# A change to a kernel

A Trainium2 kernel in raw Bass. Each change is traced through the code before it is run; then its result is given, and at the end why.

## The inputs

From the reference program:

~~~python
kernel_name = 'mk_gps_d1_gnn_r8_9b73bc'
~~~

The reference program's inputs, by name, type and shape:

~~~text
x: float32 [1250, 512]
src: int32 [21250]
dst: int32 [21250]
L0_gnn_gate_W: float32 [512, 4]
L0_gnn_gate_b: float32 [4]
L0_gnn_Wl: float32 [4, 2, 512, 512]
L0_gnn_bl: float32 [4, 2, 512]
L0_gnn_Wr: float32 [4, 2, 512, 512]
L0_mix_w_qkv: float32 [512, 1536]
L0_mix_w_out: float32 [512, 512]
L0_mix_b_out: float32 [512]
L0_ffn_gate_w: float32 [16, 512]
L0_ffn_expert_bias: float32 [16]
L0_ffn_shared_gate_up: float32 [1024, 512]
L0_ffn_shared_down: float32 [512, 512]
L0_ffn_expert_gate_up: float32 [16, 1024, 512]
L0_ffn_expert_down: float32 [16, 512, 512]
~~~

## The kernel

This version passes the check below. Parts that the changes do not touch are left out, as marked.

~~~python
import math
from contextlib import ExitStack
import concourse.bass as bass
from concourse import mybir
from concourse.alu_op_type import AluOpType as ALU
F32, F32R, BF16 = mybir.dt.float32, mybir.dt.float32r, mybir.dt.bfloat16
I16, I32, U32 = mybir.dt.int16, mybir.dt.int32, mybir.dt.uint32
ACT = mybir.ActivationFunctionType
AX = mybir.AxisListType
P = 128
N, D, E = 1250, 512, 21250
NT = math.ceil(N / P)
NP = NT * P
LAST = N - (NT - 1) * P
KD = D // P
# ... lines 16 to 31 left out
GE = 4
GSEL = 2
GTILES = (GSEL * N + GE * P) // P
# ... lines 35 to 37 left out
K2 = 2 * KD
# ... lines 39 to 54 left out
def program(nc, x, src, dst, gate_w, gate_b, wl, bl, wr, w_qkv, w_out, b_out, ffn_gate, ffn_bias,
# ... lines 56 to 60 left out
    size = {F32: 4, F32R: 4, BF16: 2, I16: 2, I32: 4, U32: 4}
    place = [0]
    def here(name, shape, dtype):
        n = size[dtype]
        for s in shape[1:]:
            n *= s
        t = at(name, shape, dtype, place[0])
        place[0] += (n + 31) // 32 * 32
        assert base + place[0] <= nc.sbuf_usable_end, (name, place[0])
        return t
# ... lines 71 to 112 left out
    idx8 = here("idx8", [P, NT, 8], U32)
# ... lines 114 to 143 left out
    agt = [here(f"agt{s}", [P, KD, P], F32R) for s in "HL"]
    owt = [here(f"owt{s}", [P, KD, P], F32R) for s in "HL"]
    assert place[0] <= R0
    GL = at("GL", [P, NT, D], F32R, X0 + NT * D * 4)
    XN_H = at("XN_H", [P, NT, D], F32R, R0)
    place[0] = R0
    GH = here("GH", [P, NT, D], F32R)
    AXT = here("AXT", [P, KD, NP], F32)
    W1R = at("W1R", [P, K2, D], F32, place[0] + K2 * D * 4)
    W1 = [here(f"W1{s}", [P, K2, D], F32R) for s in "HL"]
    W20 = place[0]
    W2R = at("W2R", [P, K2, D], F32, place[0] + K2 * D * 4)
    W2 = [here(f"W2{s}", [P, K2, D], F32R) for s in "HL"]
    tr = [here(f"tr{i}", [P, D], F32) for i in range(2)]
# ... lines 158 to 170 stand in the diff
    upper4 = here("upper4", [P, P], F32)
    ones4 = here("ones4", [P, P], F32)
    cnt4 = here("cnt4", [P, 6, GE], F32)
    cnt4_i = here("cnt4_i", [P, GE], I32)
    rank4 = here("rank4", [P, NT, GE], F32)
    tmp4 = here("tmp4", [P, NT, GE], F32)
    astage = [here(f"astage{i}", [P, AROW], F32) for i in range(2)]
    assert place[0] <= W20 + 2 * K2 * D * 4
    place[0] = X0 + NT * D * 4
    GUW = [here(f"GUW{s}", [P, 2, KD, GU], F32R) for s in "HL"]
    DNW = [here(f"DNW{s}", [P, 2, KD, D], F32R) for s in "HL"]
    raw = here("raw", [P, WB, D], F32)
    xg = here("xg", [P, ROW], F32)
# ... lines 184 to 189 left out
    meta = here("meta", [P, 2, 2], F32)
    y_gate = here("y_gate", [P, 1], F32)
    y_tok = here("y_tok", [P, 1], U32)
# ... lines 193 to 205 left out
    f8i = here("f8i", [P, NT, 8], U32)
# ... lines 207 to 210 left out
    pref = here("pref", [P, NT, NE], F32)
    tmp16 = here("tmp16", [P, NT, NE], F32)
    gsel = here("gsel", [P, TOPK, NT], F32)
    gsum = here("gsum", [P, 2, NT], F32)
    sl = here("sl", [P, TOPK, NT], F32)
    sl_u = here("sl_u", [P, TOPK, NT], U32)
    cnt = here("cnt", [P, 6, NE], F32)
    cnt_i = here("cnt_i", [P, NE], I32)
    live = here("live", [P, 4, NE], F32)
    io16p = here("io16p", [P, NE], F32)
    which = here("which", [P, 2, NE, NE], F32)
    upper = here("upper", [P, P], F32)
    ones2 = here("ones2", [P, P], F32)
# ... lines 224 to 230 stand in the diff
    ready = {n: sem(n) for n in (
        "x_zero", "edge_fill", "edge_in", "wqkv_in", "small_in", "consts", "chain", "pool_chain",
        "edge_keys", "edge_pe", "edge_bounds", "bounds_out", "xn_done", "var_done", "std_done",
        "xt_pe", "xt_done", "lg_pe", "ex_max", "ex_exp",
        "q_pe", "q_exp", "q_done", "k_pe", "k_exp", "k_done", "v_pe", "v_done", "kv_pe", "kv_done",
        "at_pe", "den_pe", "den_done", "at_factor", "at_whole", "at_h", "at_done", "wo_h", "wo_l", "o_pe", "o_done", "mix_setup",
        "hot_ready", "lhot_ready", "long_pe", "long_done", "at_ready", "win_pe", "win_done",
        "bias_added", "xn_h", "xn_l", "conv_done", "conv_l", "ag_low_pe", "ag_pe", "ag_inv", "ag_scaled", "ag_tpe", "ag_done",
        "gm_made", "gm_sel", "gm_rank", "gm_slots", "gs_fill", "gs_put", "gs_in",
        "ar_pe", "ar_h", "ar_d", "ar_made", "x_out", "w1_in", "w2_in", "w1_h", "w1_l", "w2_h", "w2_l", "b1_in", "b2_in",
        "hs_h", "hs_l", "l1_pe", "t_done", "gh_done", "gl_done",
        "ar_in", "ow_in", "cv_pe", "cv_h", "cv_d", "cv_l", "ag2_pe", "ag2_s", "agt_pe", "agt_h", "agt_l",
        "owt_pe", "owt_h", "owt_l", "pr_pe", "ep_read", "ep_done", "meta_ok", "g_chain", "g_idx", "y2_added",
# ... lines 244 to 252 left out
    S = ready
# ... lines 254 to 256 left out
    def wait_first(eng, name, value):
        eng.wait_ge(S[name], value)
        eng.sem_inc(S["waited"], 1)
    def tiles_of(eng, e):
        s = eng.value_load(gn_i[0:1, e:e + 1], min_val=e, max_val=GTILES - GE + e)
        n = eng.value_load(gn_i[0:1, GE + e:GE + e + 1], min_val=1, max_val=NT)
        return s, n
    def tiles_made(eng):
        s, n = tiles_of(eng, GE - 1)
        return eng.snap(s + n, min_val=GE, max_val=GTILES)
    def tile_counter(eng, name):
        count = eng.alloc_register(name)
        eng.reg_mov(count, 0)
        return count
    def tiles_before(eng, count, e):
        return eng.snap(count, min_val=e, max_val=GTILES - GE + e)
    def chosen_tiles(eng, count, e, n, tile, between=lambda: None):
        tile(tiles_before(eng, count, e), True)
        eng.reg_add(count, count, 1)
        between()
        with eng.If(n > 1):
            with eng.Fori(1, n):
                tile(eng.snap(count, min_val=e + 1, max_val=GTILES - GE + e), False)
                eng.reg_add(count, count, 1)
    def counts_banks():
        return [(B[5][:, :], 0, 4), (B[6][:, :], 4, 4), (B[7][:, 0:2 * P], 8, 2)]
    def routed_tile(eng, count):
        eng.reg_add(count, count, 1)
        return eng.snap(count, min_val=1, max_val=ROUTED + 1)
    def bank4(b):
        return B[b][:, :].rearrange("p (k n) -> p k n", k=KD)
# ... lines 288 to 307 left out
    def _(sp):
# ... lines 309 to 326 left out
        for t in range(NT, TILES + 1, per):
            n = min(per, TILES + 1 - t)
            sp.dma_start(slots[t * P:(t + n) * P, :].rearrange("(t p) c -> p t c", p=P),
                         fill[:, :].unsqueeze(1).to_broadcast([P, n, ROW])).then_inc(S["f_filled"], 16)
# ... lines 331 to 334 left out
            for k, t in ((0, wr), (KD, wl)):
                sp.dma_start(W1R[:, k:k + KD, :], t[e, 0].rearrange("(k p) n -> p k n", p=P)).then_inc(S["w1_in"], 16)
        def second_weights(e):
            for k, t in ((0, wr), (KD, wl)):
                sp.dma_start(W2R[:, k:k + KD, :], t[e, 1].rearrange("(k p) n -> p k n", p=P)).then_inc(S["w2_in"], 16)
        def row_bias(dest, e, m, name):
            sp.dma_start(dest[:, :], bl[e, m, :].partition_broadcast(P)).then_inc(S[name], 16)
        sp.wait_ge(S["o_pe"], NT)
        first_weights(0)
        sp.wait_ge(S["o_done"], NT)
        sp.dma_start(out[0:(NT - 1) * P, :].rearrange("(t p) d -> p t d", p=P), X[:, 0:NT - 1, :]).then_inc(S["x_out"], 16)
        sp.dma_start(out[(NT - 1) * P:N, :], X[0:LAST, NT - 1, :]).then_inc(S["x_out"], 16)
# ... lines 347 to 353 stand in the diff
            sp.dma_start(counts[i * P:(i + 1) * P, :], astage[i % 2][:, :]).then_inc(t_out[i % 2], 16)
        sp.wait_ge(S["gs_put"], 16 * NT * GSEL)
        sp.dma_start(gs[:, :, :], chosen_ids.rearrange("(t p) c -> p t c", p=P)).then_inc(S["gs_in"], 16)
# ... lines 357 to 362 stand in the diff
                        for t in t_out:
# ... lines 364 to 370 stand in the diff
                        wait_first(sp, "ep_read", s + 1)
                        row_bias(b2, e, 1, "b2_in")
            sp.wait_ge(S["l1_pe"], (e + 1) * NT)
            if e + 1 < GE:
                first_weights(e + 1)
                row_bias(b1, e + 1, 0, "b1_in")
        for r in range(WB // RB):
            w = sh_gu[r * RB * P:(r + 1) * RB * P, :] if r < 2 else sh_dn
            sp.dma_start(raw[:, r * RB:(r + 1) * RB, :], w.rearrange("(q p) d -> p q d", p=P)).then_inc(raw_in[r], 16)
        made = tiles_made(sp)
        wait_first(sp, "pr_pe", made)
        sp.dma_start(fg_raw[:, :], ffn_gate).then_inc(S["f_small"], 16)
# ... lines 383 to 388 stand in the diff
                         out[t0 * P:(t0 + X_TILES) * P, :].rearrange("(t p) d -> p t d", p=P)).then_inc(x_in[t0 // X_TILES], 16)
        sp.wait_ge(S["x_zero"], 2)
        sp.dma_start(X[0:LAST, NT - 1, :], out[(NT - 1) * P:N, :]).then_inc(x_in[-1], 16)
        def expert_at(j):
            return sp.value_load(nt_i[0:1, bass.ds(LIVE_OF + j, 1)], min_val=0, max_val=NE - 1)
        def raw_blocks(e, r):
            w = ex_gu[bass.ds(e, 1), r * RB * P:(r + 1) * RB * P, :] if r < 2 else ex_dn[bass.ds(e, 1)]
            sp.dma_start(raw[:, r * RB:(r + 1) * RB, :], w.rearrange("o (q p) d -> p (o q) d", p=P)).then_inc(raw_in[r], 16)
        tile_no = sp.alloc_register("sp_tile")
        sp.reg_mov(tile_no, NT - 1)
        def next_rows():
            g = sp.snap(tile_no, min_val=NT - 1, max_val=TILES - 1)
# ... lines 401 to 431 left out
    def _(pool):
        done = [0]
        def link(ins):
            done[0] += 1
            ins.then_inc(S["pool_chain"], 1)
            pool.wait_ge(S["pool_chain"], done[0])
# ... lines 438 to 444 left out
        link(pool.affine_select(out=ident[:, :], in_=ident[:, :], compare_op=ALU.not_equal, fill=1.0,
                                base=0, pattern=[[-1, P]], channel_multiplier=1))
        link(pool.memset(valid[:, :], 1.0))
        link(pool.affine_select(out=valid[:, :], in_=valid[:, :], compare_op=ALU.is_ge, fill=0.0,
                                base=N - 1, pattern=[[-P, NT]], channel_multiplier=-1))
# ... lines 450 to 471 left out
        link(pool.affine_select(out=heads[:, :, :], in_=heads[:, :, :], compare_op=ALU.is_ge, fill=0.0,
                                base=0, pattern=[[P, HP], [1, P]], channel_multiplier=-P // 2))
        link(pool.affine_select(out=heads[:, :, :], in_=heads[:, :, :], compare_op=ALU.is_ge, fill=0.0,
                                base=P // 2 - 1, pattern=[[-P, HP], [-1, P]], channel_multiplier=P // 2))
        pool.wait_ge(S["bounds_out"], 1)
        for h in range(HP):
            last = pool.tensor_copy(V[:, :, h, P:P + 1], valid[:, :].unsqueeze(2))
# ... lines 479 to 482 left out
        pool.tensor_tensor(X[:, :, :], X[:, :, :], bo[:, :].unsqueeze(1).to_broadcast([P, NT, D]), ALU.add)\
            .then_inc(S["bias_added"], 1)
        for i in range(NT):
            pool.wait_ge(S["xn_h"], i + 1)
            pool.tensor_tensor(XN_L[:, i, :], XN[:, i, :], XN_H[:, i, :].bitcast(F32), ALU.subtract).then_inc(S["xn_l"], 1)
# ... lines 488 to 490 left out
        pool.iota(padid[:, :], pattern=[[0, 16]], base=N, channel_multiplier=1)
        pool.memset(ones4[:, :], 1.0)
        pool.memset(yg[:, :], 0.0)
        link(pool.memset(upper4[:, :], 1.0))
        link(pool.affine_select(out=upper4[:, :], in_=upper4[:, :], compare_op=ALU.is_gt, fill=0.0,
                                base=0, pattern=[[1, P]], channel_multiplier=-1))
# ... lines 497 to 499 left out
        for i in range(NT):
            r = P if i < NT - 1 else LAST
            for k in range(GSEL):
                pool.indirect_dma_start(
                    out=chosen_ids, out_offset=bass.IndirectOffsetOnAxis(ap=sl4_u[0:r, k, i:i + 1], axis=0),
                    in_=nid[0:r, i, :], in_offset=None).then_inc(S["gs_put"], 16)
        pool.wait_ge(S["f_filled"], 16 * (1 + math.ceil((TILES + 1 - NT) / 8)))
        pool.indirect_dma_start(
            out=out, out_offset=bass.IndirectOffsetOnAxis(ap=padid[:, 0:1], axis=0),
            in_=yg[:, :], in_offset=None, compute_op=ALU.add).then_inc(S["y2_added"], 16)
        def take(which, g):
            pool.tensor_copy(idx[which][:, :], gs[:, bass.ds(g, 1), 0]).then_inc(S["g_idx"], 1)
        def row_counts():
            pool.indirect_dma_start(
                out=arow[:, :], out_offset=None, in_=counts,
                in_offset=bass.IndirectOffsetOnAxis(ap=idx[0][:, 0:1], axis=0)).then_inc(S["ar_in"], 16)
# ... lines 516 to 519 left out
        take(0, 0)
        pool.wait_ge(S["g_idx"], 1)
        row_counts()
        def add_chosen(g, taken):
            wait_first(pool, "ep_done", g + 1)
            take(2, g)
            wait_first(pool, "g_idx", taken)
            pool.indirect_dma_start(
                out=out, out_offset=bass.IndirectOffsetOnAxis(ap=idx[2][:, 0:1], axis=0),
                in_=yg[:, :], in_offset=None, compute_op=ALU.add).then_inc(S["y2_added"], 16)
        def own_rows(g, taken, stored=None):
            wait_first(pool, "owt_pe", g + 1)
            take(1, g)
            if stored is not None:
                for t in t_out:
                    pool.wait_ge(t, stored)
            wait_first(pool, "g_idx", taken)
            pool.indirect_dma_start(
# ... lines 538 to 564 stand in the diff
        for t in x_in:
            pool.wait_ge(t, 32)
        link(pool.memset(XR[:, :, D:ROW], 0.0))
        pool.memset(XR[:, :, GCOL + TOPK:GCOL + TOPK + 1], 1.0)
        pool.iota(XR[:, :, SCOL + TOPK], pattern=[[P, NT]], base=0, channel_multiplier=1, **imprecise)
        link(pool.iota(XR[:, :, TCOL], pattern=[[P, NT]], base=0, channel_multiplier=1, **imprecise))
        pool.sem_inc(S["f_consts"], 1)
        pool.iota(io16[:, :], pattern=[[1, NE]], base=0, channel_multiplier=0, **imprecise)
        pool.iota(io16p[:, :], pattern=[[1, NE]], base=1, channel_multiplier=0, **imprecise)
        pool.iota(slot[:, :], pattern=[[0, 1]], base=0, channel_multiplier=1, **imprecise)
        pool.memset(ones2[:, :], 1.0)
        link(pool.memset(upper[:, :], 1.0))
        link(pool.affine_select(out=upper[:, :], in_=upper[:, :], compare_op=ALU.is_gt, fill=0.0,
# ... lines 578 to 580 left out
        pool.iota(meta[:, :, 1], pattern=[[0, 2]], base=DUMP, channel_multiplier=1, **imprecise)
        pool.memset(nt_i[:, 0:1], NT)
        link(pool.memset(meta[:, :, 0], 0.0))
# ... lines 584 to 622 left out
    def _(act):
# ... lines 624 to 689 left out
        def counts_high(g):
            act.wait_ge(S["cv_pe"], g + 1)
            for bank, a, n in counts_banks()[0:2]:
                last = act.activation(conv[:, a:a + n, :], bank.rearrange("p (a n) -> p a n", n=P), ACT.Copy)
            last.then_inc(S["cv_h"], 1)
# ... lines 695 to 712 left out
            act.wait_ge(S["ag_pe"], i + 1)
            act.wait_ge(S["ag_inv"], i + 1)
            if i >= 2:
                act.wait_ge(S["ag_tpe"], i - 1)
            act.activation(tr[i % 2][:, :], B[3 + i % 2][:, :], ACT.Copy, scale=inv_nat[:, i:i + 1]).then_inc(S["ag_scaled"], 1)
            if i + 2 < NT:
                act.activation(aconv[i % 2][:, :, :], AT[:, :, cols(i + 2)], ACT.Copy).then_inc(S["conv_done"], 1)
        act.sem_inc(S["ag2_s"], 1)
        act.wait_ge(S["gm_slots"], 1)
        def own_high(g):
            act.wait_ge(S["owt_pe"], g + 2)
            act.activation(owt[0][:, :, :], bank4(4), ACT.Relu).then_inc(S["owt_h"], 1)
        def chosen_tile(g, first):
# ... lines 726 to 741 stand in the diff
                u = e * NT + i
                if u + 2 < GE * NT:
# ... lines 744 to 749 stand in the diff
                    counts_high(0)
            _, n = tiles_of(act, e)
            def next_weights():
# ... lines 753 to 758 stand in the diff
            act.activation(dest, bank4(PREP_BANKS[q % PRING]), ACT.Copy).then_inc(S["prep_h"], 1)
        act.wait_ge(S["var_done"], 2)
        act.activation(rstd[:, 1, :], rstd[:, 0, :], ACT.Sqrt).then_inc(S["std_done"], 1)
        act.preload_act_table(ACT.Sigmoid)
        def logits_out(i):
            act.wait_ge(S["f_lg"], i + 1)
            act.activation(lgT[:, cols(i)], B[5][0:NE, 0:P], ACT.Copy).then_inc(S["f_lgdone"], 1)
        for i in range(NT):
            act.wait_ge(S["xt_pe"], NT + i + 1)
            act.activation(xft[i % 2][:, :, :], bank4(i % 2), ACT.Copy).then_inc(S["xt_done"], 1)
            if i >= 1:
                logits_out(i - 1)
        logits_out(NT - 1)
        act.wait_ge(S["xt_tpe"], 1)
        act.activation(xt[0][:, :, :], bank4(2), ACT.Copy).then_inc(S["xt_h"], 1)
# ... lines 774 to 776 left out
        def xt_high(n):
            act.wait_ge(S["xt_tpe"], n)
            act.activation(xt[0][:, :, :], bank4(2), ACT.Copy).then_inc(S["xt_h"], 1)
# ... lines 780 to 787 left out
        def tile(e, first, shared_next=None):
            g = act.snap(tile_no, min_val=0, max_val=TILES - 1)
            par = (e + 1) & 1 if first else None
            def blocks(*qs):
                for q in qs if first else ():
# ... lines 793 to 797 left out
                    act.activation(dest.rearrange("p o k n -> p (o k) n"), bank4(PREP_BANKS[q % PRING]),
# ... lines 799 to 807 left out
            act.activation(ht[0][:, :, :], bank4(2), ACT.Copy).then_inc(S["ht_h"], 1)
# ... lines 809 to 813 left out
    def _(dve):
        done = [0]
        def link(ins):
            done[0] += 1
            ins.then_inc(S["chain"], 1)
            dve.wait_ge(S["chain"], done[0])
        def normalise(dest, round):
# ... lines 821 to 832 left out
            link(dve.tensor_tensor(rstd[:, 3, :], rstd[:, 2, :], rstd[:, 2, :], ALU.mult))
            link(dve.tensor_tensor(rstd[:, 3, :], rstd[:, 3, :], rstd[:, 0, :], ALU.mult))
            link(dve.tensor_scalar(rstd[:, 3, :], rstd[:, 3, :], -0.5, 1.5, ALU.mult, ALU.add))
            link(dve.tensor_tensor(rstd[:, 3, :], rstd[:, 3, :], rstd[:, 2, :], ALU.mult))
            for i in range(NT):
                dve.tensor_scalar(dest[:, i, 0:D], X[:, i, :], mv[:, i, 0:1], rstd[:, 3, i:i + 1],
                                  ALU.subtract, ALU.mult).then_inc(S["xn_done"], 1)
# ... lines 840 to 846 left out
        link(dve.scalar_tensor_tensor(e_f[:, :, 3, :], e_f[:, :, 2, :], float(KEY), e_f[:, :, 0, :],
                                      op0=ALU.mult, op1=ALU.add))
# ... lines 849 to 860 left out
        link(dve.scalar_tensor_tensor(ok[:, 2, :], ok[:, 0, :], win[:, 1:2], ok[:, 2, :], op0=ALU.is_lt, op1=ALU.mult))
        link(dve.tensor_tensor(ok[:, 0, :], ok[:, 2, :], it_t[:, 0, :], ALU.mult))
        link(dve.tensor_tensor(ok[:, 1, :], ok[:, 2, :], it_t[:, 1, :], ALU.mult))
        link(dve.tensor_reduce(lohi[:, 0:2], ok[:, 0:2, :], AX.X, ALU.max))
        link(dve.tensor_scalar(lohi[:, 2:3], lohi[:, 1:2], -1.0, 256.0, ALU.mult, ALU.add))
# ... lines 866 to 871 left out
        link(dve.tensor_tensor(row_d[:, :], row_f[:, 2 * NW:3 * NW], row_f[:, NW:2 * NW], ALU.subtract))
# ... lines 873 to 878 left out
        link(dve.tensor_tensor(lg[:, :, 0:GE], B[6][:, 0:NT * GE].rearrange("p (t e) -> p t e", e=GE),
                               gb[:, :].unsqueeze(1).to_broadcast([P, NT, GE]), ALU.add))
        link(dve.tensor_reduce(lt[:, 0, :], lg[:, :, 0:GE], AX.X, ALU.max))
        link(dve.tensor_tensor(lg[:, :, 0:GE], lg[:, :, 0:GE], lt[:, 0, :].unsqueeze(2).to_broadcast([P, NT, GE]),
                               ALU.subtract))
# ... lines 884 to 887 left out
        link(dve.tensor_tensor(lg[:, :, 0:GE], lg[:, :, 0:GE], lt[:, 2, :].unsqueeze(2).to_broadcast([P, NT, GE]),
                               ALU.mult))
# ... lines 890 to 896 left out
        for k in range(GSEL):
            link(dve.tensor_tensor(pick4[:, k, :, :], idxf[:, :, k:k + 1].to_broadcast([P, NT, GE]),
                                   io8[:, 0:GE].unsqueeze(1).to_broadcast([P, NT, GE]), ALU.is_equal))
        link(dve.tensor_tensor(M4[:, 0:NT, :], pick4[:, 0, :, :], pick4[:, 1, :, :], ALU.add))
        link(dve.tensor_tensor(coef[:, :, :], M4[:, 0:NT, :], lg[:, :, 0:GE], ALU.mult))
# ... lines 902 to 905 left out
        def one_hots(slot, v, tile_col, window):
            dve.tensor_scalar(low1[:, slot, v, :], iota_low[:, :], lowT[:, tile_col], None, ALU.is_equal)
            return dve.tensor_scalar(key1[:, slot, v, :], iota_key[:, :], keyT[:, tile_col],
                                     neg_win[:, window], ALU.subtract, ALU.is_equal)
# ... lines 910 to 937 left out
        def at_low(n):
            (c, w), h = CHUNKS[n // HP], n % HP
            dve.wait_ge(S["at_h"], n + 1)
            dve.tensor_tensor(QL[:, h, c:c + w], expo[n % 3][:, 0:w], QH[:, h, c:c + w].bitcast(F32), ALU.subtract)\
# ... lines 942 to 945 left out
        dve.tensor_tensor(WO[2][:, :, :], WO[0][:, :, :], WO[1][:, :, :].bitcast(F32), ALU.subtract).then_inc(S["wo_l"], 1)
        for n in range(12):
# ... lines 948 to 953 left out
            dve.tensor_tensor(r, B[n % 2][:, 0:w], r, ALU.mult).then_inc(S["at_whole"], 1)
# ... lines 955 to 964 left out
        link(dve.tensor_tensor(M4[:, 0:NT, :], M4[:, 0:NT, :], valid[:, :].unsqueeze(2).to_broadcast([P, NT, GE]), ALU.mult))
# ... lines 966 to 989 left out
        def low_counts(i):
            with dve.If(long > 0):
                dve.wait_ge(S["conv_done"], i + 1)
                dve.wait_ge(S["ag_low_pe"], i + 1)
                dve.tensor_tensor(aconv_low[:, :, :], AT[:, :, cols(i)], aconv[i % 2][:, :, :].bitcast(F32), ALU.subtract)\
                    .then_inc(S["conv_l"], 1)
        def rest(dest, source, high):
            return dve.tensor_tensor(dest, source, high.bitcast(F32), ALU.subtract)
        def w1_low(e, k):
            dve.wait_ge(S["w1_h"], e * K2 + k + 1)
            rest(W1[1][:, k, :], W1R[:, k, :], W1[0][:, k, :]).then_inc(S["w1_l"], 1)
        def w2_low(e, k):
            dve.wait_ge(S["w2_h"], e * K2 + k + 1)
            rest(W2[1][:, k, :], W2R[:, k, :], W2[0][:, k, :]).then_inc(S["w2_l"], 1)
        def rows_low(u):
            i = u % NT
            dve.wait_ge(S["hs_h"], u + 1)
            rest(hs[i % 2][1][:, :, :], XT[:, :, cols(i)], hs[i % 2][0][:, :, :])
            rest(hs[i % 2][3][:, :, :], AXT[:, :, cols(i)], hs[i % 2][2][:, :, :]).then_inc(S["hs_l"], 1)
        def rows_out(i):
            dve.wait_ge(S["ag_tpe"], i + 1)
            dve.tensor_copy(AXT[:, :, cols(i)], bank4(i % 2)).then_inc(S["ag_done"], 1)
        def chosen_slots():
# ... lines 1013 to 1019 left out
            link(dve.tensor_tensor_scan(cnt4[:, 3, :], cnt4[:, 2, :], cnt4[:, 1, :], 0.0, ALU.mult, ALU.add))
            link(dve.tensor_tensor(cnt4[:, 4, :], cnt4[:, 3, :], cnt4[:, 1, :], ALU.subtract))
            dve.tensor_copy(gn_i[:, 0:GE], cnt4[:, 4, :])
            dve.tensor_copy(gn_i[:, GE:2 * GE], cnt4[:, 1, :])
            link(dve.tensor_scalar(cnt4[:, 5, :], cnt4[:, 4, :], float(P), None, ALU.mult))
            link(dve.tensor_tensor(rank4[:, :, :], B[2][:, 0:NT * GE].rearrange("p (t e) -> p t e", e=GE),
                                   cnt4[:, 5, :].unsqueeze(1).to_broadcast([P, NT, GE]), ALU.add))
            for k in range(GSEL):
                link(dve.tensor_tensor(tmp4[:, :, :], rank4[:, :, :], pick4[:, k, :, :], ALU.mult))
# ... lines 1029 to 1049 left out
            link(dve.tensor_copy(rows[:, COEF:COEF + GE], coef[:, i, :]))
            dve.sem_inc(S["ar_made"], 1)
            if i >= 2:
                w1_low(0, i - 2)
            if i >= 1:
                rows_out(i - 1)
            if i == 4:
                chosen_slots()
        rows_low(0)
        rows_low(1)
        rows_out(NT - 1)
        dve.sem_inc(S["owt_l"], 1)
# ... lines 1062 to 1067 stand in the diff
                dve.tensor_copy(conv[:, a:a + n, :], bank.rearrange("p (a n) -> p a n", n=P)).then_inc(S["cv_d"], 1)
            with dve.If(long > 0):
                dve.wait_ge(S["cv_h"], g + 1)
                dve.wait_ge(S["cv_d"], g + 1)
# ... lines 1072 to 1085 stand in the diff
            for i in range(NT):
                u = e * NT + i
                dve.wait_ge(S["l1_pe"], u + 1)
                if i == 0:
                    dve.wait_ge(S["b1_in"], 16 * (e + 1))
                if u >= 2:
                    dve.wait_ge(t_out[i % 2], 16 * ((NT + u) // 2))
                    dve.wait_ge(S["gh_done"], u - 1)
                dve.tensor_tensor(tr[i % 2][:, :], B[2 - i % 2][:, :], b1[:, :], ALU.add).then_inc(S["t_done"], 1)
                if u + 2 < GE * NT:
                    rows_low(u + 2)
                dve.wait_ge(S["gh_done"], u + 1)
# ... lines 1098 to 1138 stand in the diff
            dve.wait_ge(S["prep_h"], q + 1)
            pair = [w[:, 0, :, cols(q)] for w in GUW] if q < GU // P else [w[:, 0, :, cols(q - GU // P)] for w in DNW]
            low_part(pair[1], pair[0], bank4(PREP_BANKS[q % PRING]), "prep_l")
        dve.wait_ge(S["fgt_pe"], 1)
        dve.tensor_copy(fgT[:, :, :], B[2][:, 0:KD * NE].rearrange("p (k e) -> p k e", e=NE)).then_inc(S["fgt_done"], 1)
        normalise(XR, 1)
        STEPS = 8
        def gates(n, c, shared=None):
            def row(c0, c1):
                return xg[:, c0:c1] if shared is None else XR[:, shared, c0:c1]
            def step(k, ins):
                ins.then_inc(S["t_chain"], 1)
                dve.wait_ge(S["t_chain"], c + k)
            if shared is None:
                dve.wait_ge(S["xg_in"], n * 16)
            step(1, dve.tensor_copy(y_gate[:, :], meta[:, 1, 0:1]))
            step(2, dve.tensor_copy(y_tok[:, :], meta[:, 1, 1:2]))
            step(3, dve.tensor_copy(meta[:, 1, :], meta[:, 0, :]))
            step(4, dve.tensor_copy(meta[:, 0, 1:2], row(TCOL, TCOL + 1)))
            step(5, dve.scalar_tensor_tensor(gprod[:, :], row(SCOL, SCOL + 4), slot[:, 0:1], row(GCOL, GCOL + 4),
                                             op0=ALU.is_equal, op1=ALU.mult))
            step(6, dve.tensor_scalar(slot[:, :], slot[:, :], float(P), None, ALU.add))
            step(7, dve.tensor_reduce(meta[:, 0, 0:1], gprod[:, :], AX.X, ALU.add))
# ... lines 1162 to 1165 left out
        low_part(xt[1][:, :, :], xt[0][:, :, :], bank4(2), "xt_l")
# ... lines 1167 to 1172 left out
        def tile(e, first, shared_next=None):
            g = dve.snap(tile_no, min_val=0, max_val=TILES - 1)
            par = (e + 1) & 1 if first else None
            def blocks(*qs):
                for q in qs if first else ():
# ... lines 1178 to 1180 left out
                    low_part(pair[1], pair[0], bank4(PREP_BANKS[q % PRING]), "prep_l")
            blocks(0, 1, 2)
            dve.wait_ge(S["sig_done"], g + 1)
            dve.tensor_tensor(ug[:, :], sig[:, :], B[0][:, :], ALU.mult).then_inc(S["t_chain"], 1)
# ... lines 1185 to 1187 left out
            dve.tensor_tensor(hid[:, :], ug[:, :], B[1][:, :], ALU.mult).then_inc(S["hid_done"], 1)
            blocks(7)
            dve.wait_ge(S["xt_h"], g + 2)
            low_part(xt[1][:, :, :], xt[0][:, :, :], bank4(2), "xt_l")
# ... lines 1192 to 1196 left out
            low_part(ht[1][:, :, :], ht[0][:, :, :], bank4(2), "ht_l")
            blocks(9, 10, 11)
            dve.reg_add(tile_no, tile_no, 1)
        def choose():
            dve.wait_ge(S["f_small"], 32)
            dve.wait_ge(S["f_aff"], 1)
            link(dve.tensor_tensor(score[:, :, :], aff[:, :, :], fb[:, :].unsqueeze(1).to_broadcast([P, NT, NE]), ALU.add))
# ... lines 1204 to 1210 left out
        def pick_gates():
            for k in range(TOPK):
                link(dve.tensor_tensor(pick[:, k, :, :], f8f[:, :, k:k + 1].to_broadcast([P, NT, NE]),
                                       io16[:, :].unsqueeze(1).to_broadcast([P, NT, NE]), ALU.is_equal))
                link(dve.tensor_tensor(tmp16[:, :, :], pick[:, k, :, :], aff[:, :, :], ALU.mult))
                link(dve.tensor_reduce(gsel[:, k, :], tmp16[:, :, :], AX.X, ALU.add))
        def count_picks():
# ... lines 1218 to 1221 left out
            for k in range(TOPK):
                link(dve.tensor_tensor(XR[:, :, GCOL + k], gsel[:, k, :], gsum[:, 1, :], ALU.mult))
            link(dve.tensor_tensor(tmp16[:, :, :], pick[:, 0, :, :], pick[:, 1, :, :], ALU.add))
            link(dve.tensor_tensor(tmp16[:, :, :], tmp16[:, :, :], pick[:, 2, :, :], ALU.add))
            link(dve.tensor_tensor(M[:, 0:NT, :], tmp16[:, :, :], valid[:, :].unsqueeze(2).to_broadcast([P, NT, NE]), ALU.mult))
# ... lines 1227 to 1231 left out
        def place():
# ... lines 1233 to 1239 left out
            link(dve.tensor_tensor_scan(cnt[:, 3, :], cnt[:, 2, :], cnt[:, 1, :], float(NT), ALU.mult, ALU.add))
            link(dve.tensor_tensor(cnt[:, 4, :], cnt[:, 3, :], cnt[:, 1, :], ALU.subtract))
            link(dve.tensor_scalar(cnt[:, 4, :], cnt[:, 4, :], float(P), None, ALU.mult))
            link(dve.tensor_scalar(live[:, 0, :], cnt[:, 1, :], 1.0, None, ALU.min))
            link(dve.tensor_tensor_scan(live[:, 1, :], cnt[:, 2, :], live[:, 0, :], 0.0, ALU.mult, ALU.add))
            link(dve.tensor_tensor(live[:, 2, :], live[:, 1, :], live[:, 0, :], ALU.mult))
            link(dve.tensor_tensor(which[:, 0, :, :], live[:, 2, :].unsqueeze(1).to_broadcast([P, NE, NE]),
                                   io16p[:, :].unsqueeze(2).to_broadcast([P, NE, NE]), ALU.is_equal))
            for m, (of, first) in enumerate(((cnt[:, 1, :], 1), (io16[:, :], LIVE_OF))):
                link(dve.tensor_tensor(which[:, 1, :, :], which[:, 0, :, :], of.unsqueeze(1).to_broadcast([P, NE, NE]), ALU.mult))
                link(dve.tensor_reduce(live[:, 3, :], which[:, 1, :, :], AX.X, ALU.add))
                link(dve.tensor_copy(nt_i[:, first:first + NE], live[:, 3, :]))
            link(dve.tensor_copy(nt_i[:, LIVE_N:LIVE_N + 1], live[:, 1, NE - 1:NE]))
            ranks = B[3][:, 0:NT * NE].rearrange("p (t e) -> p t e", e=NE)
            link(dve.tensor_tensor(score[:, :, :], ranks, cnt[:, 4, :].unsqueeze(1).to_broadcast([P, NT, NE]), ALU.add))
            for k in range(TOPK):
                link(dve.tensor_tensor(tmp16[:, :, :], score[:, :, :], pick[:, k, :, :], ALU.mult))
# ... lines 1257 to 1266 left out
    def _(pe):
# ... lines 1268 to 1288 left out
        for g, n in ((0, P), (1, ET - P)):
            pe.transpose(T[:, g, 0, 0:n], e_f[0:n, g, 3, :], ident[0:n, 0:n])
            pe.transpose(T[:, g, 1, 0:n], e_f[0:n, g, 1, :], ident[0:n, 0:n])
            for k in range(2):
                c = k * ET + g * P
                last = pe.matmul(B[3][0:NW, c:c + n], e_mm[0:n, g, k:k + 1].to_broadcast([n, NW]), ident[0:n, 0:n],
# ... lines 1295 to 1388 left out
        def count_rows(i):
            def one(counts, a, stop):
                bank, a0, _ = next(b for b in counts_banks() if b[1] <= a < b[1] + b[2])
# ... lines 1392 to 1444 left out
        def first_layer(e, i):
# ... lines 1446 to 1450 left out
            pe.wait_ge(S["hs_l"], u + 1)
            rows = hs[i % 2]
            for k in range(K2):
                if i == 0:
                    pe.wait_ge(S["w1_l"], e * K2 + k + 1)
                for n, (a, b) in enumerate(((0, 0), (0, 1), (1, 0))):
                    last = pe.matmul(B[2 - i % 2][:, :], rows[2 * (k // KD) + a][:, k % KD, :], W1[b][:, k, :],
                                     start=k == 0 and n == 0, stop=k == K2 - 1 and n == 2)
            last.then_inc(S["l1_pe"], 1)
        def second_layer(rows, k0, begun):
            for k in range(KD):
                for n, (a, b) in enumerate(((0, 0), (0, 1), (1, 0))):
# ... lines 1463 to 1478 stand in the diff
                last = pe.transpose(B[4][:, cols(k)], own[:, cols(k)], ident[:, :])
            last.then_inc(S["owt_pe"], 1)
        def counts_back(g):
            pe.wait_ge(S["ar_in"], g * 16 + 16)
            for a in range(NT):
                bank, a0, _ = next(b for b in counts_banks() if b[1] <= a < b[1] + b[2])
                last = pe.transpose(bank[:, cols(a - a0)], arow[:, cols(a)], ident[:, :])
            last.then_inc(S["cv_pe"], 1)
        count = tile_counter(pe, "pe_chosen")
        for e in range(GE):
            _, n = tiles_of(pe, e)
# ... lines 1490 to 1496 stand in the diff
            def chosen_tile(g, first):
                pe.wait_ge(S["cv_h"], g + 1)
                pe.wait_ge(S["cv_d"], g + 1)
                pe.wait_ge(S["ag2_s"], g + 1)
                if first:
                    pe.wait_ge(S["t_done"], e * NT + NT - 1)
                def rows_there(a):
                    if first:
                        pe.wait_ge(S["gl_done"], e * NT + a + 1)
                summed(B[2][:, :], conv, GH, GL, between=rows_there, parts=range(NT - 1))
                with pe.If(long > 0):
                    pe.wait_ge(S["gl_done"], e * NT + NT)
# ... lines 1509 to 1531 stand in the diff
            last.then_inc(S["prep_pe"], 1)
        def logits(i):
            if i == 0:
                pe.wait_ge(S["fgt_done"], 1)
            pe.wait_ge(S["xt_done"], NT + i + 1)
            if i >= 1:
                pe.wait_ge(S["f_lgdone"], i)
            product(B[5][0:NE, 0:P], [(fgT[:, k, :], xft[i % 2][:, k, :]) for k in range(KD)])\
                .then_inc(S["f_lg"], 1)
        def shared_block(q):
            if q % RB == 0:
                pe.wait_ge(raw_in[q // RB], 16)
# ... lines 1544 to 1546 left out
        wait_first(pe, "cv_h", last_tile + 2)
        wait_first(pe, "cv_d", last_tile + 2)
        with pe.If(long > 0):
            wait_first(pe, "cv_l", last_tile + 2)
# ... lines 1551 to 1590 left out
        def down(g, after=lambda k: None):
# ... lines 1592 to 1597 left out
        def tile(e, first, shared_next=None):
            g = pe.snap(tile_no, min_val=0, max_val=TILES - 1)
            par = e & 1
            def block(q):
                if first:
# ... lines 1603 to 1638 left out
def kernel(**inputs):
# ... lines 1640 to 1644 left out
    for name in _INS:
        a = np.ascontiguousarray(inputs[name])
        arrays[f"in_{name}"] = a
        args.append(nc.dram_tensor(f"in_{name}", a.shape, mybir.dt.from_np(a.dtype), kind="ExternalInput").ap())
    args.append(nc.dram_tensor("out_rows", (N + P, D), F32, kind="ExternalOutput").ap())
# ... lines 1650 to 1652 left out
~~~

## The check

Each version is built for the chip and then run in the instruction-level simulator with its race detector on. The run must end, and the outputs must be finite and agree with the reference within bounds. A version can fail by a data race, a semaphore race, a deadlock, NaN or inf, wrong values, a read of memory that it has not written, or a refusal by the build. The simulator fills memory that was never written with NaN and refuses most reads of bytes that still belong to an earlier tile.

## Change 1, to the kernel above

~~~diff
--- before.py
+++ after.py
@@ -158,13 +158,13 @@
     b1 = here("b1", [P, D], F32)
     b2 = here("b2", [P, D], F32)
     yg = here("yg", [P, D], F32)
-    metas = [here(f"meta{s}", [P, 16], F32) for s in "BC"]
+    metas = [here(f"meta{s}", [P, 16], F32) for s in "BCD"]
     idx = [here(f"idx{s}", [P, 1], U32) for s in "AOY"]
     sl4 = here("sl4", [P, GSEL, NT], F32)
     sl4_u = here("sl4_u", [P, GSEL, NT], U32)
     nid = here("nid", [P, NT, 16], U32)
     padid = here("padid", [P, 16], U32)
-    gs = here("gs", [P, GTILES + 1, 16], U32)
+    gs = here("gs", [P, GTILES + 2, 16], U32)
     place[0] = W20
     aconv = [here(f"aconv{i}", [P, NT, P], F32R) for i in range(2)]
     aconv_low = here("aconv_low", [P, NT, P], F32R)
@@ -224,7 +224,7 @@
     B = [ctx.enter_context(nc.psum_tensor(f"B{i}", [P, 512], F32)) for i in range(8)]
     counts = nc.dram_tensor("counts", [ROWS, AROW], F32, kind="Internal").ap()
     hidden = nc.dram_tensor("hidden", [ROWS, D], F32, kind="Internal").ap()
-    chosen_ids = nc.dram_tensor("chosen_ids", [(GTILES + 1) * P, 16], U32, kind="Internal").ap()
+    chosen_ids = nc.dram_tensor("chosen_ids", [(GTILES + 2) * P, 16], U32, kind="Internal").ap()
     slots = nc.dram_tensor("slots", [(TILES + 1) * P, ROW], F32, kind="Internal").ap()
     def sem(name):
         return ctx.enter_context(nc.semaphore(name))
@@ -347,7 +347,7 @@
         sp.wait_ge(S["gm_made"], 1)
         row_bias(b1, 0, 0, "b1_in")
         row_bias(b2, 0, 1, "b2_in")
-        sp.dma_start(chosen_ids.rearrange("(t p) c -> p t c", p=P), padid[:, :].unsqueeze(1).to_broadcast([P, GTILES + 1, 16]))\
+        sp.dma_start(chosen_ids.rearrange("(t p) c -> p t c", p=P), padid[:, :].unsqueeze(1).to_broadcast([P, GTILES + 2, 16]))\
             .then_inc(S["gs_fill"], 16)
         for i in range(NT):
             sp.wait_ge(S["ar_made"], i + 1)
@@ -357,6 +357,9 @@
         for e in range(GE):
             for i in range(NT):
                 sp.wait_ge(S["t_done"], e * NT + i + 1)
+                if i == 0 and e > 0:
+                    s, _ = tiles_of(sp, e)
+                    wait_first(sp, "ow_in", s * 16)
                 sp.dma_start(hidden[i * P:(i + 1) * P, :], tr[i % 2][:, :]).then_inc(t_out[i % 2], 16)
                 if i == 0:
                     if e == 0:
@@ -364,7 +367,6 @@
                             sp.wait_ge(t, 16 * NT // 2)
                         sp.wait_ge(S["ag_pe"], NT)
                     else:
-                        s, _ = tiles_of(sp, e)
                         sp.wait_ge(S["pr_pe"], s)
                     second_weights(e)
                     if e > 0:
@@ -383,6 +385,7 @@
         sp.dma_start(fb[:, :], ffn_bias.partition_broadcast(P)).then_inc(S["f_small"], 16)
         for name in ("cv_h", "cv_d", "meta_ok"):
             sp.wait_ge(S[name], made + 1)
+        wait_first(sp, "ar_in", made * 16 + 32)
         wait_first(sp, "y2_added", made * 16 + 16)
         for t0 in range(0, NT - 1, X_TILES):
             sp.dma_start(X[:, t0:t0 + X_TILES, :],
@@ -538,27 +541,32 @@
                 out=own[:, :], out_offset=None, in_=hidden,
                 in_offset=bass.IndirectOffsetOnAxis(ap=idx[1][:, 0:1], axis=0)).then_inc(S["ow_in"], 16)
         def next_counts(g, taken):
-            pool.wait_ge(S["cv_pe"], g + 1)
-            wait_first(pool, "meta_ok", g + 1)
-            take(0, g + 1)
+            pool.wait_ge(S["cv_pe"], g + 2)
+            wait_first(pool, "meta_ok", g + 2)
+            take(0, g + 2)
             wait_first(pool, "g_idx", taken)
             row_counts()
+        pool.wait_ge(S["cv_pe"], 1)
+        pool.wait_ge(S["meta_ok"], 1)
+        take(0, 1)
+        pool.wait_ge(S["g_idx"], 2)
+        row_counts()
         count = tile_counter(pool, "pool_chosen")
         for e in range(GE):
             _, n = tiles_of(pool, e)
             g = tiles_before(pool, count, e)
-            next_counts(g, g * 3 + 2)
-            own_rows(g, g * 3 + 3, (e + 2) * 16 * NT // 2)
+            next_counts(g, g * 3 + 3)
+            own_rows(g, g * 3 + 4, (e + 2) * 16 * NT // 2)
             pool.reg_add(count, count, 1)
             with pool.If(n > 1):
                 with pool.Fori(1, n):
                     g = pool.snap(count, min_val=e + 1, max_val=GTILES - GE + e)
-                    own_rows(g, g * 3 + 1)
                     next_counts(g, g * 3 + 2)
-                    add_chosen(g - 1, g * 3 + 3)
+                    own_rows(g, g * 3 + 3)
+                    add_chosen(g - 1, g * 3 + 4)
                     pool.reg_add(count, count, 1)
             g = tiles_before(pool, count, e + 1)
-            add_chosen(g - 1, g * 3 + 1)
+            add_chosen(g - 1, g * 3 + 2)
         wait_first(pool, "y2_added", tiles_made(pool) * 16 + 16)
         link(pool.memset(X[96:P, NT - 1, :], 0.0))
         pool.sem_inc(S["x_zero"], 1)
@@ -726,16 +734,11 @@
             act.wait_ge(S["ag2_pe"], g + 1)
             act.wait_ge(S["meta_ok"], g + 1)
             act.activation(agr[:, :], B[2][:, :], ACT.Copy, scale=metas[0][:, 0:1]).then_inc(S["ag2_s"], 1)
-            if first:
-                counts_high(g + 1)
-            else:
-                own_high(g)
+            counts_high(g + 1)
+            if not first:
+                own_high(g - 1)
             act.wait_ge(S["agt_pe"], g + 1)
             act.activation(agt[0][:, :, :], bank4(3), ACT.Copy).then_inc(S["agt_h"], 1)
-            if first:
-                own_high(g)
-            else:
-                counts_high(g + 1)
         count = tile_counter(act, "act_chosen")
         for e in range(GE):
             for i in range(NT):
@@ -744,6 +747,8 @@
                     rows_high(u + 2)
                 act.wait_ge(S["t_done"], u + 1)
                 act.activation(GH[:, i, :], tr[i % 2][:, :], ACT.Relu).then_inc(S["gh_done"], 1)
+                if e > 0 and i == 0:
+                    own_high(tiles_before(act, count, e) - 1)
                 for k in W2_AFTER.get(i, ()):
                     w2_high(e, k)
                 if i == NT - 3 and e == 0:
@@ -753,6 +758,7 @@
                 for k in range(K2 if e + 1 < GE else 0):
                     w1_high(e + 1, k)
             chosen_tiles(act, count, e, n, chosen_tile, next_weights)
+        own_high(tiles_before(act, count, GE) - 1)
         for q in range(WB):
             act.wait_ge(S["prep_pe"], q + 1)
             dest = GUW[0][:, 0, :, cols(q)] if q < GU // P else DNW[0][:, 0, :, cols(q - GU // P)]
@@ -1062,6 +1068,7 @@
         dve.sem_inc(S["ep_read"], 1)
         dve.wait_ge(S["ar_in"], 16)
         dve.tensor_copy(metas[0][:, :], arow[:, INV:AROW]).then_inc(S["meta_ok"], 1)
+        link(dve.memset(metas[1][:, :], 0.0))
         def counts_rest(g):
             dve.wait_ge(S["cv_pe"], g + 1)
             for bank, a, n in counts_banks()[2:3]:
@@ -1072,14 +1079,17 @@
                 for bank, a, n in counts_banks():
                     last = rest(conv_low[:, a:a + n, :], bank.rearrange("p (a n) -> p a n", n=P), conv[:, a:a + n, :])
                 last.then_inc(S["cv_l"], 1)
-        def epilogue(g, e):
+        def own_low(g):
+            dve.wait_ge(S["owt_h"], g + 1)
+            dve.scalar_tensor_tensor(owt[1][:, :, :], bank4(4), 0.0, owt[0][:, :, :].bitcast(F32),
+                                     op0=ALU.max, op1=ALU.subtract).then_inc(S["owt_l"], 1)
+        def epilogue(g, e, meta_at):
             dve.wait_ge(S["pr_pe"], g + 1)
             dve.wait_ge(S["y2_added"], g * 16 + 16)
             dve.wait_ge(S["b2_in"], 16 * (e + 1))
             dve.tensor_tensor(yg[:, :], B[0][:, :], b2[:, :], ALU.add).then_inc(S["ep_read"], 1)
             dve.wait_ge(S["ep_read"], g + 2)
-            dve.wait_ge(S["g_chain"], g + 1)
-            dve.tensor_scalar(yg[:, :], yg[:, :], 0.0, metas[1][:, 1 + e:2 + e], ALU.max, ALU.mult).then_inc(S["ep_done"], 1)
+            dve.tensor_scalar(yg[:, :], yg[:, :], 0.0, metas[meta_at][:, 1 + e:2 + e], ALU.max, ALU.mult).then_inc(S["ep_done"], 1)
         count = tile_counter(dve, "dve_chosen")
         for e in range(GE):
             _, n = tiles_of(dve, e)
@@ -1098,41 +1108,34 @@
                 dve.scalar_tensor_tensor(GL[:, i, :], tr[i % 2][:, :], 0.0, GH[:, i, :].bitcast(F32),
                                          op0=ALU.max, op1=ALU.subtract).then_inc(S["gl_done"], 1)
                 if e > 0 and i == 0:
-                    epilogue(tiles_before(dve, count, e) - 1, e - 1)
+                    own_low(tiles_before(dve, count, e) - 1)
+                    epilogue(tiles_before(dve, count, e) - 1, e - 1, 1)
                 for k in W2_AFTER.get(i, ()):
                     w2_low(e, k)
                 if i == NT - 3 and e == 0:
                     counts_rest(0)
-            def own_low(g):
-                dve.wait_ge(S["owt_h"], g + 1)
-                dve.scalar_tensor_tensor(owt[1][:, :, :], bank4(4), 0.0, owt[0][:, :, :].bitcast(F32),
-                                         op0=ALU.max, op1=ALU.subtract).then_inc(S["owt_l"], 1)
             def chosen_tile(g, first):
-                if first:
-                    counts_rest(g + 1)
-                else:
-                    own_low(g)
-                    epilogue(g - 1, e)
-                dve.wait_ge(S["agt_h"], g + 1)
-                rest(agt[1][:, :, :], bank4(3), agt[0][:, :, :]).then_inc(S["agt_l"], 1)
-                if first:
-                    own_low(g)
-                else:
-                    counts_rest(g + 1)
-                if first and e == 0:
-                    pass
-                else:
-                    dve.wait_ge(S["ep_done"], g)
+                counts_rest(g + 1)
+                dve.tensor_copy(metas[2][:, :], metas[1][:, :]).then_inc(S["g_chain"], 1)
+                dve.wait_ge(S["g_chain"], g * 2 + 1)
                 dve.tensor_copy(metas[1][:, :], metas[0][:, :]).then_inc(S["g_chain"], 1)
-                dve.wait_ge(S["g_chain"], g + 1)
+                dve.wait_ge(S["g_chain"], g * 2 + 2)
                 dve.wait_ge(S["ag2_s"], g + 2)
                 dve.wait_ge(S["ar_in"], g * 16 + 32)
                 dve.tensor_copy(metas[0][:, :], arow[:, INV:AROW]).then_inc(S["meta_ok"], 1)
+                if not first:
+                    own_low(g - 1)
+                dve.wait_ge(S["agt_h"], g + 1)
+                rest(agt[1][:, :, :], bank4(3), agt[0][:, :, :]).then_inc(S["agt_l"], 1)
+                if not first:
+                    epilogue(g - 1, e, 2)
+                    dve.wait_ge(S["ep_done"], g)
             def next_weights():
                 for k in range(K2 if e + 1 < GE else 0):
                     w1_low(e + 1, k)
             chosen_tiles(dve, count, e, n, chosen_tile, next_weights)
-        epilogue(tiles_before(dve, count, GE) - 1, GE - 1)
+        own_low(tiles_before(dve, count, GE) - 1)
+        epilogue(tiles_before(dve, count, GE) - 1, GE - 1, 1)
         def low_part(dest_l, dest_h, bank, done_sem):
             return dve.tensor_tensor(dest_l, bank, dest_h.bitcast(F32), ALU.subtract).then_inc(S[done_sem], 1)
         for q in range(WB):
@@ -1463,16 +1466,14 @@
                     last = pe.matmul(B[0][:, :], rows[a][:, k, :], W2[b][:, k0 + k, :], start=not begun and k == 0 and n == 0,
                                      stop=begun and k == KD - 1 and n == 2, skip_group_check=True)
             return last
-        def own_product(g, e, first):
-            if first:
-                pe.wait_ge(S["w2_l"], e * K2 + KD)
-            pe.wait_ge(S["ep_read"], g + 1)
-            pe.wait_ge(S["owt_l"], g + 2)
-            second_layer(owt, 0, False)
         def summed_product(g, e):
             pe.wait_ge(S["w2_l"], e * K2 + K2)
+            pe.wait_ge(S["ep_read"], g + 1)
             pe.wait_ge(S["agt_l"], g + 1)
-            second_layer(agt, KD, True).then_inc(S["pr_pe"], 1)
+            second_layer(agt, KD, False)
+        def own_product(g):
+            pe.wait_ge(S["owt_l"], g + 2)
+            second_layer(owt, 0, True).then_inc(S["pr_pe"], 1)
         def own_transposed(g):
             pe.wait_ge(S["ow_in"], g * 16 + 16)
             for k in range(KD):
@@ -1490,7 +1491,9 @@
             for i in range(NT):
                 first_layer(e, i)
                 if i == 0 and e > 0:
+                    own_transposed(tiles_before(pe, count, e) - 1)
                     summed_product(tiles_before(pe, count, e) - 1, e - 1)
+                    own_product(tiles_before(pe, count, e) - 1)
                 if i == NT - 3 and e == 0:
                     pe.wait_ge(S["ar_made"], NT)
                     counts_back(0)
@@ -1509,23 +1512,21 @@
                     pe.wait_ge(S["cv_l"], g + 1)
                     low_summed(B[2][:, :], conv_low, GH)
                 summed(B[2][:, :], conv, GH, GL, begun=True, between=rows_there, parts=(NT - 1,)).then_inc(S["ag2_pe"], 1)
-                if first:
-                    counts_back(g + 1)
-                else:
-                    own_transposed(g)
+                counts_back(g + 1)
+                if not first:
+                    own_transposed(g - 1)
                     summed_product(g - 1, e)
                 pe.wait_ge(S["ag2_s"], g + 2)
                 for k in range(KD):
                     last = pe.transpose(B[3][:, cols(k)], agr[:, cols(k)], ident[:, :])
                 last.then_inc(S["agt_pe"], 1)
-                if first:
-                    own_transposed(g)
-                else:
-                    counts_back(g + 1)
-                own_product(g, e, first)
+                if not first:
+                    own_product(g - 1)
             chosen_tiles(pe, count, e, n, chosen_tile)
         last_tile = tiles_before(pe, count, GE) - 1
+        own_transposed(last_tile)
         summed_product(last_tile, GE - 1)
+        own_product(last_tile)
         def weight_block(q):
             for k in range(KD):
                 last = pe.transpose(B[PREP_BANKS[q % PRING]][:, cols(k)], raw[:, q, cols(k)], ident[:, :])
~~~

### Trace

1. Hunks in order.
- Allocation: a third `metas` tile; `gs` and `chosen_ids` grow to `GTILES + 2` tiles; the pad fill grows with them.
- SP: `ow_in` wait before the first `hidden` store of expert e > 0; `tiles_of` moved up; `ar_in` wait before the X reload.
- Pool: `next_counts` fetches tile g+2; a prologue fetches tile 1; order and `g_idx` counts change.
- ACT: `counts_high(g+1)` always first; `own_high` lags one tile, with calls at i == 0 and after the loop.
- DVE: memset of `metas[1]`; `own_low` lags; three-deep `metas` shift; `g_chain` counts 2 a tile; `epilogue` takes `meta_at`.
- PE: `summed_product` opens B[0], `own_product` closes it; `own_transposed` lags; touches B[0], B[3], B[4], B[5..7], `agt`, `owt`.

2. Sizes. N = 1250, NT = 10, GTILES = (2500 + 512) // 128 = 23. `take(0, g + 2)` reads at most index 22 + 2 = 24, inside 25 tiles filled from `padid`. Growth is two 64-byte rows. Bounds hold.

3. `g_idx` counts. The two prologue takes give 2. First tile g: 3g+2 before, `next_counts` 3g+3, `own_rows` 3g+4. In the loop, 3g+1 stand before tile g (g = 1: 4), then 3g+2, 3g+3, 3g+4. After the loop the count g' has 3g'+1, and `add_chosen` makes 3g'+2, the start value of the next first tile. With n = 1, g = 0: 4 then `taken` = 5. All agree.

4. `arow` and `ar_in`. The gather of tile j raises `ar_in` to 16(j+1). The prologue gather of tile 1 waits `cv_pe` 1 and `meta_ok` 1, both readers of tile 0. `next_counts(g)` waits `cv_pe` g+2 (`counts_back(g + 1)`) and `meta_ok` g+2 (DVE `chosen_tile(g)` copy of tile g+1). Those readers wait `g * 16 + 32`, and the next gather is issued only after them, so one gather is in flight. The total is made + 2 gathers, 16·made + 32, which is SP's new wait.

5. Is there a cycle through Pool? `next_counts(g)` needs `meta_ok` g+2. DVE gives it after `counts_rest(g + 1)` and `ag2_s` g+2, before `own_low(g - 1)`. PE `own_transposed(g - 1)` needs `ow_in` of g−1, issued in Pool's previous trip. `own_rows(g)` waits `owt_pe` g+1; `own_high` waits g+2 for tile g, so tile g−1's transpose gives g+1 (the initial increment is left out). PE reaches it after `counts_back(g + 1)`. `epilogue(g - 1)` needs `y2_added` 16g, from `add_chosen(g - 2)` in trip g−1, which needs `ep_done` g−1 from DVE tile g−1. At an expert boundary SP waits `ow_in` 16s, issued in the last trip of the earlier expert without needing SP. No cycle shows.

6. `metas`. In tile g: `metas[2]` takes g−1, `metas[1]` takes g, `metas[0]` takes g+1. `epilogue(g - 1, e, 2)` reads g−1; the boundary epilogue reads `metas[1]`, the last tile. The second copy reads `metas[0]`, written by the `meta_ok` copy of the previous tile. DVE never waits on `meta_ok` itself. Between them lie DVE waits: `agt_h` of tile g−1 does not follow that copy, but `ag2_s`(g) does and comes later. `counts_rest(g + 1)` waits `cv_pe` g+2, needing gather g+1... issued by `next_counts(g - 1)` after `meta_ok` g+1, which is that copy. The chain closes the read. The overwrite of `metas[2]` follows `ep_done` g. After a boundary epilogue reading `metas[1]`, the overwrite comes ten layers later with no `ep_done` wait on DVE in between for a first tile; Pool's `add_chosen` waits `ep_done` s, but gather s+1 was issued before it. PE's `gl_done` waits follow later DVE instructions, and `cv_pe` s+2 comes after `summed`, which waits `gl_done` increments of DVE instructions issued after the epilogue. The Trainium skill (PSUM) calls the VectorE queue strict FIFO; this remains a lesser doubt.

7. B[5..7] and `conv`. PE `counts_back(g + 1)` overwrites banks that ACT and DVE read for tile g; PE waited `cv_h`, `cv_d` g+1 at the tile's head, and `cv_l` when long > 0. ACT writes `conv` after `cv_pe` g+2, which follows the `summed` that read it. Ordered.

8. B[4] and `owt`. `own_transposed(g - 1)` writes B[4], last read by `own_low(g - 2)`. PE ran `own_product(g - 2)` earlier, waiting `owt_l` g, which is that read. ACT's `own_high(g - 1)` writes `owt[0]` after `owt_pe` g+1, later on PE than `own_product(g - 2)`; the Trainium skill (TensorE) has matmuls completing in program order. Closed.

9. B[3]. PE's transposes in tile g write B[3], read by ACT `agt_h`(g−1) and DVE `agt_l`(g−1). For a later tile `summed_product(g - 1)` waits `agt_l` g beforehand; for a first tile the boundary call does. `agt` is rewritten by ACT after `agt_pe` g+1, behind `summed_product(g - 1)` on PE. No overlap.

10. B[0]. `summed_product(g)` starts the group after `ep_read` g+1, the read of tile g−1's epilogue (initial 1, tile j gives j+2). For `summed_product(g - 1)` in tile g that is, where tile g−1 is not a first tile, `epilogue(g - 2)`, at the end of DVE tile g−1, needing `pr_pe` g−1 from PE's tile g−1 end. Available. Both products cover all 512 columns; only the order of summation changes. `w2_l` at e·K2+K2 covers both halves of W2. SP reloads W2R after `pr_pe` s, now raised by the last reader.

11. `hidden` and `tr`. The lagged `own` gather of tile s−1 reads `hidden`, and SP's store at i == 0 waits `ow_in` 16s, its completion. One `own` gather flies at a time because of `owt_pe`. DVE at i = 0 runs `own_low(s - 1)`, needing ACT's `own_high` after `gh_done`, needing PE's transpose after `first_layer(e, 0)`. Each precedes its waiter.

12. Reuse after the phase. `raw`, `xg`, GUW sit at X0 + NT·D·4 over GL and onward; the addresses of `arow`, `own` are left out. Two trailing gathers land late; SP waits for them before X only. The `raw` loads are unchanged and follow `l1_pe`. `idx[0]` is rewritten after `cv_pe`, which follows the gather that read it. PE's tail waits `cv_h` last_tile+2, unchanged in count. The new memset is linked; `done` continues the static chain, and the next chain user on DVE follows in order.

13. Weighing. Counts on `g_idx`, `ar_in`, `g_chain`, `owt_*`, `ep_read` agree and no deadlock appears. The riskiest accesses are the `metas` shift, closed by `wait_first(pool, "meta_ok", g + 2)` through `cv_pe`, and the final extra gather into `arow`, closed for SP by `wait_first(sp, "ar_in", made * 16 + 32)`. A race on the first-tile overwrite of `metas[1]` is possible but not shown. The forecast is a pass.

Verdict before the run: it passes the check (chance of passing: 62 in 100).

### Result

The version passed the check. It also gave the right result on a Trainium2 chip.

## Why change 1 passed

A near version read memory that it had not written, or went out of bounds:

~~~text
RuntimeError: Attempt to read data for sbuf tensor metaC_143 (id: 100) accessed memory that's potentially conflicting with
  - key1_99 (line 60, 
~~~

From that version to this one:

~~~diff
--- before.py
+++ after.py
@@ -1069,4 +1069,5 @@
         dve.wait_ge(S["ar_in"], 16)
         dve.tensor_copy(metas[0][:, :], arow[:, INV:AROW]).then_inc(S["meta_ok"], 1)
+        link(dve.memset(metas[1][:, :], 0.0))
         def counts_rest(g):
             dve.wait_ge(S["cv_pe"], g + 1)
~~~

The weakest place is the new three-deep shift in DVE's `chosen_tile`. Its first instruction, `dve.tensor_copy(metas[2][:, :], metas[1][:, :])`, runs on every tile, including g = 0. There it reads `metas[1]` before the next copy, from `metas[0]`, has first written it. With the names built from "BCD", `metas[1]` is `metaC`.

The rule comes from the check and the message: most reads are refused while the bytes still belong to an earlier tile. The added `link(dve.memset(metas[1][:, :], 0.0))` writes all 16 columns under that name, and `link` waits on `chain` before DVE goes on.

The near version lacks only that line. Its message names `metaC_143` as read and `key1_99` as the conflicting tensor. `key1`'s placement is left out, so it is likely the earlier holder of those bytes, and this copy at g = 0 is the only printed read of `metas[1]` that comes ahead of any write to it.

Before the change, `metas[1]` needed no fill: its first access was the write from `metas[0]`, and `epilogue` read it afterwards.

The value copied at g = 0 is never used. `epilogue(g - 1, e, 2)` runs only under `if not first`, after that tile has refilled `metas[2]`. The near version would therefore likely be harmless on a chip (not run).

The trace in hindsight. The forecast was right, but the trace missed the deciding risk. Step 6 never ran the `metas` shift at g = 0, where `metas[1]` has no writer except the memset. Step 12 noted only that the memset "is linked", and step 13 credited the `meta_ok` wait.

Step 6's "ten layers later" is false: the boundary epilogue stands at i == 0, so nine layers (i = 1 to 9) follow. Step 12's "Two trailing gathers land late" is false too: `counts_back(g + 1)` of the last tile waits for gather `made`, so only gather `made` + 1 lands with no reader. Step 5's "without needing SP" fails where n = 1: the last trip is then the first tile, whose `own_rows` waits on `t_out`. SP issued those stores before its `ow_in` wait, so no cycle forms.

The counts in steps 2 to 5 and 7 to 11 hold on recount. Step 5 rested on the left-out initial `owt_pe` increment, step 12 on the left-out addresses of `arow` and `own`. The race detector flagged neither the first-tile overwrite of `metas[1]` nor the trailing gather.

To carry over. When a change deepens a chain of copies between buffers (new → current → previous), run the first trip by hand and find who writes each source under its own name before it is read, even if the copied value is never used.
